# A change to a kernel

A Trainium2 kernel in raw Bass. Each change is traced through the code before it is run; then its result is given, and at the end why.

## The inputs

From the reference program:

~~~python
kernel_name = 'mk_conv_preact_d4_conv_nchw256_r2_aa28fd'
~~~

The reference program's inputs, by name, type and shape:

~~~text
x: float32 [2, 128, 48, 48]
L0_conv_W_cat: float32 [45, 128, 3, 3]
L0_conv_W_scale: float32 [128, 768, 1, 1]
L0_conv_gamma: float32 [128]
L0_conv_beta: float32 [128]
L1_conv_codebook: float32 [8192, 128]
L2_conv_Wk: float32 [1152, 128]
L2_conv_bk: float32 [1152]
L3_conv_off1_w: float32 [18, 128, 3, 3]
L3_conv_off1_b: float32 [18]
L3_conv_dw1: float32 [128, 128, 3, 3]
L3_conv_gn1_s: float32 [128]
L3_conv_gn1_b: float32 [128]
L3_conv_off2_w: float32 [18, 128, 3, 3]
L3_conv_off2_b: float32 [18]
L3_conv_dw2: float32 [128, 128, 3, 3]
L3_conv_gn2_s: float32 [128]
L3_conv_gn2_b: float32 [128]
~~~

## The kernel

This version passes the check below. Parts that the changes do not touch are left out, as marked.

~~~python
from contextlib import ExitStack
import numpy as np
import concourse.bass as bass
from concourse import mybir
P = 128
B, H, W = 2, 48, 48
HW = H * W
N = B * HW
WP = W + 2
HP = H + 2
PADDED = HP * WP
EPS = 1e-5
ROWS = 8
CH = ROWS * W
NCH = H // ROWS
TPC = CH // P
TILES = N // P
DIL = (1, 6, 12, 24, 36)
NB = len(DIL)
TAPS = 9
NG = NB * TAPS
NA = 4 * TAPS
NGP = 64
CODES = 8192
GROUPS = 8
PER = CODES // P // GROUPS
PX = 512
ROW = P + 1
NPX = N // PX
# ... lines 30 to 38 left out
def overlapped(v, half, rows):
    part, row, col = v.ap
    ap = [list(part), [row[0] * (rows - half), 2], [row[0], half], list(col)]
    return bass.AP(tensor=v.tensor, offset=v.offset, ap=ap)
# ... lines 43 to 45 left out
    def sb(self, ctx, name, shape, dt=F32):
        self.n += 1
        return ctx.enter_context(self.nc.sbuf_tensor(f"{name}_{self.n}", shape, dt))
    def ps(self, ctx, name, shape, dt=F32):
# ... lines 50 to 57 left out
    def wait_ge(self, sem, value):
        self.eng.wait_ge(sem, value)
        self.eng.sem_inc(self.spare, 1)
class Chain:
    def __init__(self, eng, sem):
        self.eng, self.sem, self.n = eng, sem, 0
    def __call__(self, ins):
        self.n += 1
        ins.then_inc(self.sem, 1)
        self.eng.wait_ge(self.sem, self.n)
class ImageNorm:
    PS = 2
    def __init__(self, tools, ctx):
        self.stats = tools.sb(ctx, "n_stats", [P, NCH, 6])
        self.mv = tools.sb(ctx, "n_mean_var", [P, 2])
        self.gg = tools.sb(ctx, "n_group", [P, 2])
        self.var = tools.sb(ctx, "n_var", [P, 1])
# ... lines 75 to 77 left out
        self.step = tools.sem(ctx, "norm_step")
# ... lines 79 to 84 left out
    def chained(self, dve, ins):
        self.steps += 1
        ins.then_inc(self.step, 1)
        dve.wait_ge(self.step, self.steps)
    def dve_moments(self, dve, src, wait=lambda q: None):
        for q in range(NCH):
            wait(q)
            last = dve.bn_stats(self.stats[:, q, :], src[:, q * CH:(q + 1) * CH])
        self.chained(dve, last)
        mean, square = self.mv[:, 0:1], self.mv[:, 1:2]
        self.chained(dve, dve.bn_aggr(self.mv[:], self.stats.rearrange("p q s -> p (q s)")))
# ... lines 96 to 100 left out
    def act(self, act, use):
        act.wait_ge(self.var_ready, use + 1)
        act.sqrt(self.tmp[:], self.var[:]).then_inc(self.rooted, 1)
        act.wait_ge(self.affine, use + 1)
    def dve_group(self, dve, use, ps):
        gg, var = self.gg, self.var[:]
# ... lines 107 to 109 left out
        self.chained(dve, dve.tensor_tensor(var, mean, mean, ALU.mult))
        self.chained(dve, dve.scalar_tensor_tensor(var, gg[:, 1:2], EPS, var, ALU.add, ALU.subtract))
        dve.sem_inc(self.var_ready, 1)
    def dve_scale(self, dve, use, gn=None):
        var, tmp, scale, shift = self.var[:], self.tmp[:], self.scale[:], self.shift[:]
# ... lines 115 to 117 left out
        self.chained(dve, dve.scalar_tensor_tensor(tmp, scale, var, scale, ALU.mult, ALU.mult))
# ... lines 119 to 122 left out
        else:
            self.chained(dve, dve.scalar_tensor_tensor(scale, scale, gn[:, 0:1], tmp, ALU.mult, ALU.mult))
            self.chained(dve, dve.tensor_tensor(shift, mean, scale, ALU.mult))
            self.chained(dve, dve.tensor_tensor(shift, gn[:, 1:2], shift, ALU.subtract))
# ... lines 127 to 130 left out
class Depthwise:
    PS = ImageNorm.PS + TAPS
    def __init__(self, tools, ctx, a, x, xpad, gm32):
        self.a, self.x, self.xpad, self.gm32 = a, x, xpad, gm32
# ... lines 135 to 147 left out
    def pe_norm(self, pe, b, ps):
        self.norm.pe(pe, b, self.gm32, ps[:, 0:2])
# ... lines 150 to 155 left out
    def act_norm(self, act, b):
        self.norm.act(act, b)
        to = self.xpad[:, b * PADDED:(b + 1) * PADDED].rearrange("p (r w) -> p r w", w=WP)[:, 1:H + 1, 1:W + 1]
        act.activation(to, self.x[:, b, :].rearrange("p (r w) -> p r w", w=W), ACT.Identity,
# ... lines 160 to 174 left out
    def tap(self, dve, b, k):
        v = self.xpad[:, b * PADDED:(b + 1) * PADDED].rearrange("p (r w) -> p r w", w=WP)
# ... lines 177 to 181 left out
    def half_tap(self, dve, b, h, k, sums):
        v = self.xpad[:, b * PADDED:(b + 1) * PADDED].rearrange("p (r w) -> p r w", w=WP)
        v = v[:, h * H // 2 + k // 3:h * H // 2 + k // 3 + H // 2, k % 3:k % 3 + W]
        xb = self.x[:, b, h * HW // 2:(h + 1) * HW // 2].rearrange("p (r w) -> p r w", w=W)
# ... lines 186 to 191 left out
def begin(nc, tools, x, xpad, gm32, moments, loads):
    with ExitStack() as ctx:
# ... lines 194 to 202 left out
        def _(sp):
            sp.dma_start(x[:, 0, :], loads[0][1][:, 0, :]).then_inc(x_in[0], 16)
            sp.dma_start(gm32, loads[1][1]).then_inc(gm_in, 16)
            sp.dma_start(x[:, 1, :], loads[0][1][:, 1, :]).then_inc(x_in[1], 16)
            for to, array in loads[2:]:
                sp.dma_start(to, array).then_inc(loaded, 16)
            sp.wait_ge(loaded, 16 * len(loads[2:]))
        @block.gpsimd
        def _(pool):
            pool.memset(xpad[:], 0.0).then_inc(zeroed, 1)
        @block.vector
        def _(dve):
            for b in range(B):
# ... lines 216 to 220 left out
                dve.tensor_copy(moments[:, b, :], norm.mv[:])
        @block.tensor
        def _(pe):
            pe.wait_ge(gm_in, 16)
            for b in range(B):
                norm.pe(pe, b, gm32, ps[:])
        @block.scalar
        def _(act):
            for b in range(B):
                norm.act(act, b)
                act.wait_ge(zeroed, 1)
                to = xpad[:, b * PADDED:(b + 1) * PADDED].rearrange("p (r w) -> p r w", w=WP)
                act.activation(to[:, 1:H + 1, 1:W + 1], x[:, b, :].rearrange("p (r w) -> p r w", w=W),
                               ACT.Identity, bias=norm.shift[:], scale=norm.scale[:]).then_inc(applied, 1)
def guidance(nc, tools, xpad, w_guide, ident, ident_b, a_sel, b_sel, wta, wtb, beside):
    SLOTS, M = 2, B * TPC
    with ExitStack() as ctx:
        gps = [tools.ps(ctx, "g_ps", [P, 512])[:, 0:CH] for _ in range(SLOTS)]
        gtp = [tools.ps(ctx, "gt_ps", [P, 512])[:, 0:CH] for _ in range(SLOTS)]
        wap = [tools.ps(ctx, "wa_ps", [P, 1024], BF16)[0:3 * NA, 0:B * CH] for _ in range(SLOTS)]
        wbp = [tools.ps(ctx, "wb_ps", [P, 1024], BF16)[0:3 * TAPS, 0:B * CH] for _ in range(SLOTS)]
        gsb = tools.sb(ctx, "g_sb", [P, SLOTS, CH])
        mx = tools.sb(ctx, "g_max", [P, M * NB])
# ... lines 244 to 251 left out
        step = tools.sem(ctx, "soft_step")
# ... lines 253 to 260 left out
        def _(pool):
            beside.pool(pool)
        @block.sync
        def _(sp):
            beside.sp(sp)
        @block.tensor
        def _(pe):
            def conv(r, s):
                pe.wait_ge(g_saved, r + 1)
                for t in range(TAPS):
                    for b in range(B):
                        at = b * PADDED + r * (ROWS * WP) + (t // 3) * WP + t % 3
                        win = xpad[:, bass.ds(at, ROWS * WP)].rearrange("p (r w) -> p r w", w=WP)[:, :, 0:W]
# ... lines 274 to 276 left out
            def turn(r, s):
                pe.wait_ge(g_saved, SLOTS + r + 1)
                pe.wait_ge(shifted, r + 1)
                for t in range(TPC):
                    mm = pe.transpose(gtp[s][:, t * P:(t + 1) * P], gsb[:, s, t * P:(t + 1) * P], ident)
                mm.then_inc(turned, 1)
            def turn_back(r, s):
                pe.wait_ge(split_done, 1 + r + 1)
                pe.wait_ge(saved, r + 1)
                for b in range(B):
                    for t in range(TPC):
                        w = w3[:, s, B * t + b].rearrange("p k n -> p (k n)")
                        at = slice(b * CH + t * P, b * CH + (t + 1) * P)
# ... lines 290 to 304 left out
        def _(act):
            def save(r, s):
                act.wait_ge(conv_done, r + 1)
                act.wait_ge(turned, r + 1)
                act.copy(gsb[:, s, :], gps[s]).then_inc(g_saved, 1)
# ... lines 310 to 312 left out
            def keep(r, s):
                act.wait_ge(back, SLOTS + r + 1)
                for to, ps in ((wta, wap[s]), (wtb, wbp[s])):
                    cp = act.copy(to.rearrange("p (b n) -> p b n", b=B)[:, :, r * CH:(r + 1) * CH],
# ... lines 317 to 320 left out
            for r in range(SLOTS):
                save(r, r)
            for r in range(NCH):
# ... lines 324 to 326 left out
                if r + SLOTS < NCH:
                    save(r + SLOTS, r % SLOTS)
# ... lines 329 to 331 left out
        def _(dve):
            dve.tensor_copy(ident_b, ident).then_inc(cast, 1)
# ... lines 334 to 338 left out
            for r in range(NCH):
                s = r % SLOTS
                def chained(n, ins):
                    ins.then_inc(step, 1)
                    dve.wait_ge(step, STEPS * r + n)
# ... lines 344 to 346 left out
                chained(1, dve.tensor_reduce(mx[:], g, AX, ALU.max))
                dve.tensor_tensor(e[:, s].rearrange("p (m n) k -> p m n k", m=M), g,
                                  bc(mx.rearrange("p (m n) -> p m n", m=M), TAPS), ALU.subtract).then_inc(shifted, 1)
# ... lines 350 to 358 left out
                chained(6, dve.tensor_tensor(res[:], res[:], high, ALU.subtract))
                chained(7, dve.tensor_copy(mid, res[:]))
                dve.tensor_tensor(low, res[:], mid, ALU.subtract).then_inc(split_done, 1)
# ... lines 362 to 385 left out
                        o["way"] = "pool"
                taps[0]["way"] = "acc"
            ops += taps
    return ops
def pieces(o):
    out = []
    for h in range(o["halves"]):
        start = o["r0"] + (o["n"] - o["half"]) * h
        at = start if h == 0 else o["r0"] + o["half"]
        while at < start + o["half"]:
            to = min(start + o["half"], (at // ROWS + 1) * ROWS)
            out.append((h, at - start, to - at, at, at // ROWS % 2))
            at = to
# ... lines 399 to 413 stand in the diff
        at = max(m for m, o in enumerate(ops) if o["q"] == q and o["i"] == i + 1)
        adds[at if i + 1 < POOLED else ends[q]].append(n)
    with ExitStack() as ctx:
        spread = [tools.ps(ctx, "spread", [P, 2, 512]) for _ in range(SPREADS)]
        yps = tools.ps(ctx, "y_ps", [P, 2, 512])
        buf = {way: [tools.sb(ctx, f"prod_{way}", [P, 2 * ROWS * W]) for _ in range(slots)]
               for way, slots in (("acc", ACCS), ("pool", POOLS), ("pe", DIRECTS))}
        xy_each = tools.sb(ctx, "xy_each", [P, 2 * CH])
        x_flat = x.rearrange("p b n -> p (b n)")
        spread_ready = tools.sem(ctx, "spread_ready")
        prod_ready = tools.sem(ctx, "prod_ready")
        pooled = tools.sem(ctx, "pooled")
        direct_free = tools.sem(ctx, "direct_free")
        acc_free = tools.sem(ctx, "acc_free")
        y_ready = tools.sem(ctx, "y_ready")
        y_free = tools.sem(ctx, "y_free")
# ... lines 430 to 435 left out
        def _(pe):
# ... lines 437 to 439 left out
            with pe.Fori(0, B) as b:
                def spread_op(n):
# ... lines 442 to 444 left out
                    wt, sel, kk = (wta, sel_a, o["i"] * TAPS + o["k"]) if o["i"] < 4 else (wtb, sel_b, o["k"])
                    for h in range(o["halves"]):
                        at = b * HW + (o["r0"] + (o["n"] - half) * h) * W
                        v = wt[:, bass.ds(at, half * W)].rearrange("p (r w) -> p r w", w=W)[:, :, c0:c1]
                        to = spread[n % SPREADS][:, h, 0:half * (c1 - c0)].rearrange("p (r w) -> p r w", r=half)
                        mm = pe.matmul(to, sel[:, kk, :], v, start=True, stop=True)
                    mm.then_inc(spread_ready, 1)
                def start_chunk(q):
                    pe.wait_ge(y_free, b * CHUNKS + q + 1)
                    for j in range(2):
                        v = xpad[:, bass.ds(b * PADDED + ((2 * q + j) * ROWS + 1) * WP, ROWS * WP)]
                        pe.matmul(yps[:, j, 0:CH].rearrange("p (r w) -> p r w", w=W), w_scale[:, 0, :],
                                  v.rearrange("p (r w) -> p r w", w=WP)[:, :, 1:W + 1], start=True, stop=False,
                                  skip_group_check=True)
                def add_op(n, last):
# ... lines 460 to 466 left out
                    for h, hr, rows, row, bank in pieces(o):
                        src = product(n)[:, (h * o["half"] + hr) * cols:(h * o["half"] + hr + rows) * cols]
                        dst = yps[:, bank, 0:CH].rearrange("p (r w) -> p r w", w=W)[
                            :, row % ROWS:row % ROWS + rows, o["c0"]:o["c1"]]
                        mm = pe.matmul(dst, w_scale[:, o["i"] + 1, :], src.rearrange("p (r w) -> p r w", r=rows),
                                       start=False, stop=last, skip_group_check=True)
# ... lines 473 to 475 left out
                begun = -1
                for n in range(M):
                    if n + LAG < M:
                        spread_op(n + LAG)
                    q = ops[n]["q"]
                    for m in adds[n]:
                        if q > begun:
                            start_chunk(q)
                            begun = q
                        add_op(m, last=n == ends[q] and m == adds[n][-1])
                    if n == ends[q]:
                        pe.wait_ge(acc_free, ACCS + b * n_acc + (q + 1) * POOLED)
# ... lines 488 to 493 stand in the diff
                for n, o in enumerate(ops):
                    sem, slots, count = free[o["way"]]
                    dve.wait_ge(sem, slots + b * count + last_use(of_way[n], count, slots) + 1)
                    dve.wait_ge(spread_ready, b * M + n + 1)
                    half, halves, cols = o["half"], o["halves"], o["c1"] - o["c0"]
                    v = xpad[:, bass.ds(b * PADDED + (o["r0"] + o["dy"] + 1) * WP, o["n"] * WP)]
                    v = v.rearrange("p (r w) -> p r w", w=WP)[:, :, o["c0"] + o["dx"] + 1:o["c1"] + o["dx"] + 1]
                    to = product(n)[:, 0:halves * half * cols]
                    w = spread[n % SPREADS]
                    if halves == 1:
                        to = to.rearrange("p (r w) -> p r w", r=half)
                        w = w[:, 0, 0:half * cols].rearrange("p (r w) -> p r w", r=half)
                    else:
                        to = to.rearrange("p (h r w) -> p h r w", h=2, r=half)
# ... lines 508 to 525 stand in the diff
        @block.gpsimd
        def _(pool):
            pool.sem_inc(pooled, POOLS)
            with pool.Fori(0, B) as b:
                acc = None
                for n, o in enumerate(ops):
                    if o["way"] == "acc":
                        acc = product(n).rearrange("p (r w) -> p r w", w=W)
                    if o["way"] != "pool":
                        continue
                    pool.wait_ge(prod_ready, SPREADS + b * M + n + 1)
                    pool.wait_ge(pooled, POOLS + b * n_pool + of_way[n])
                    row, cols = o["r0"] - 2 * ROWS * o["q"], o["c1"] - o["c0"]
                    to = acc[:, row:row + o["n"], o["c0"]:o["c1"]]
                    v = product(n)[:, 0:o["n"] * cols].rearrange("p (r w) -> p r w", w=cols)
# ... lines 541 to 554 stand in the diff
        ident_b = tools.sb(ctx, "ident_b", [P, P], BF16)
        with ExitStack() as ctx:
            sel_a = tools.sb(ctx, "sel_a", [3 * NA, NA, P], BF16)
            sel_b = tools.sb(ctx, "sel_b", [3 * TAPS, TAPS, P], BF16)
            id3a = tools.sb(ctx, "id3a", [3 * NA, NA])
            id3b = tools.sb(ctx, "id3b", [3 * TAPS, TAPS])
            wta = tools.sb(ctx, "wta", [3 * NA, N], BF16)
            wtb = tools.sb(ctx, "wtb", [3 * TAPS, N], BF16)
            begin(nc, tools, x, xpad, gm32, moments,
                  [(x[:], a["x"]), (gm32, a["gm32"]), (ident, a["ident"]), (gm8, a["gm8"]), (id3a[:], a["id3a"]),
                   (id3b[:], a["id3b"]), (w_guide[:], a["w_cat"]), (w_scale[:], a["w_scale"]),
                   (gb[:], a["gamma_beta"])])
            ch, cl, nc2, code_rows = codes
            with ExitStack() as parts:
                guidance(nc, tools, xpad, w_guide, ident, ident_b[:], (sel_a, id3a), (sel_b, id3b), wta, wtb,
# ... lines 570 to 576 stand in the diff
    v = slice(b * HW + (NCH - 2) * CH, (b + 1) * HW)
    at = b * (NCH // 2) + NCH // 2 - 1
    return dve.scalar_tensor_tensor(each, y[:, v], 1.0, x_flat[:, v], ALU.mult, ALU.mult, accum_out=xy[:, at:at + 1])
class Between:
    FIRST = 512
    def __init__(self, tools, ctx, x, y, stats, xy, moments, gb, gm32):
        self.x, self.y, self.stats, self.xy, self.moments, self.gb, self.gm32 = x, y, stats, xy, moments, gb, gm32
        self.mv, self.tmp = tools.sb(ctx, "bn_mv", [P, 2]), tools.sb(ctx, "bn_tmp", [P, B])
        self.s, self.t = tools.sb(ctx, "bn_scale", [P, 1]), tools.sb(ctx, "bn_shift", [P, 1])
# ... lines 586 to 591 stand in the diff
        self.moments_ready = tools.sem(ctx, "x_moments_ready")
        self.group_ready = tools.sem(ctx, "x_group_ready")
        self.group_var = tools.sem(ctx, "x_group_var")
        self.group_rooted = tools.sem(ctx, "x_group_rooted")
        self.affine = tools.sem(ctx, "z_affine")
        self.high = tools.sem(ctx, "first_high")
# ... lines 598 to 608 stand in the diff
        chain(last_moments(dve, self.x, self.y, self.stats, self.xy, each, 1))
# ... lines 610 to 623 stand in the diff
        chain(dve.scalar_tensor_tensor(one, s, mv[:, 1:2], s, ALU.mult, ALU.mult))
        chain(dve.tensor_scalar(one, one, -0.5, 1.5, ALU.mult, ALU.add))
        chain(dve.scalar_tensor_tensor(s, s, self.gb[:, 0:1], one, ALU.mult, ALU.mult))
        chain(dve.tensor_tensor(t, mv[:, 0:1], s, ALU.mult))
        chain(dve.tensor_tensor(t, self.gb[:, 1:2], t, ALU.subtract))
# ... lines 629 to 635 stand in the diff
        first = self.x[:, 0:self.FIRST]
        chain(dve.scalar_tensor_tensor(first, self.y[:, 0:self.FIRST], s, first, ALU.mult, ALU.add))
        gmean, gsquare = self.gg[:, :, 0], self.gg[:, :, 1]
        dve.wait_ge(self.group_ready, 1)
        chain(dve.tensor_copy(self.gg.rearrange("p b m -> p (b m)"), ps))
        chain(dve.tensor_tensor(var, gmean, gmean, ALU.mult))
        chain(dve.scalar_tensor_tensor(var, gsquare, EPS, var, ALU.add, ALU.subtract))
        dve.sem_inc(self.group_var, 1)
        chain(dve.tensor_scalar(self.first_shift[:], gmean, t, -1.0, ALU.subtract, ALU.mult))
        dve.wait_ge(self.group_rooted, 1)
        chain(dve.reciprocal(scale, tmp))
        chain(dve.tensor_tensor(tmp, scale, scale, ALU.mult))
        chain(dve.tensor_tensor(tmp, tmp, var, ALU.mult))
# ... lines 649 to 654 left out
        dve.tensor_tensor(zl, z, zh, ALU.subtract).then_inc(self.low, 1)
        chain(dve.scalar_tensor_tensor(self.shift[:], gmean, -1.0, scale, ALU.mult, ALU.mult))
        dve.sem_inc(self.shifts, 1)
    def pe(self, pe, ps):
        pe.wait_ge(self.moments_ready, 1)
        pe.matmul(ps, self.gm32, self.mom.rearrange("p b m -> p (b m)"), start=True, stop=True)\
# ... lines 661 to 663 left out
    def act(self, act, zh):
        act.wait_ge(self.var_ready, 1)
        act.sqrt(self.tmp[:, 0:1], self.mv[:, 1:2]).then_inc(self.rooted, 1)
        act.wait_ge(self.group_var, 1)
        act.sqrt(self.tmp[:], self.var[:]).then_inc(self.group_rooted, 1)
        act.wait_ge(self.affine, 1)
        act.activation(zh, self.x[:, 0:self.FIRST], ACT.Identity, bias=self.first_shift[:, 0:1],
                       scale=self.scale[:, 0:1]).then_inc(self.high, 1)
    def pool(self, pool, early, places):
        rest, x, y = self.rest, self.x, self.y
        cuts = [(self.FIRST, HW, 0), (HW, early, 1), (early, N, 1)]
# ... lines 675 to 691 left out
        for a, c, b in cuts:
            z, zh, zl = places(a, c)
            pool.tensor_tensor(zl, z, zh, ALU.subtract).then_inc(rest, 1)
    DONE = 12
class CodeSplit:
    SLOTS = 2
    def __init__(self, nc, tools, ctx, a, ch, cl):
        self.a, self.ch, self.cl = a, ch, cl
        self.ct = tools.sb(ctx, "codes_t", [P, self.SLOTS, PER * P])
# ... lines 701 to 703 left out
    def sp(self, sp):
        for g in range(GROUPS):
# ... lines 706 to 709 left out
    def pool(self, pool):
        for g in range(GROUPS):
            s = g % self.SLOTS
            pool.wait_ge(self.ct_in[s], 16 * (g // self.SLOTS + 1))
            pool.tensor_copy(self.ch[g], self.ct[:, s, :]).then_inc(self.high, 1)
            pool.wait_ge(self.high, g + 1)
            pool.tensor_tensor(self.cl[g], self.ct[:, s, :], self.ch[g], ALU.subtract).then_inc(self.low, 1)
class CodeRows:
    SLOTS = 2
    def __init__(self, nc, tools, ctx, a, nc2, code_rows):
        self.a, self.nc2, self.code_rows = a, nc2, code_rows
        self.cn = tools.sb(ctx, "codes_n", [P, self.SLOTS, PER, ROW])
        self.junk = tools.sb(ctx, "squares", [P, PER, P])
        self.c2 = tools.sb(ctx, "c2", [P, GROUPS * PER])
        self.cn_in = [tools.sem(ctx, "codes_n_in") for _ in range(self.SLOTS)]
        self.squared = tools.sem(ctx, "squared")
        self.appended = tools.sem(ctx, "half_norms_appended")
        self.halved = tools.sem(ctx, "halved")
        self.stored = tools.sem(ctx, "code_rows_stored")
    def sp(self, sp):
        def store(g):
            sp.wait_ge(self.appended, g + 1)
            sp.dma_start(self.code_rows[g * P:(g + 1) * P, :], self.cn[:, g % self.SLOTS].rearrange("p j c -> p (j c)"))\
                .then_inc(self.stored, 16)
        for g in range(GROUPS):
            s = g % self.SLOTS
            if g >= self.SLOTS:
                store(g - self.SLOTS)
                sp.wait_ge(self.stored, 16 * (g - self.SLOTS + 1))
            rows = self.a["codes"][g * P:(g + 1) * P, :].rearrange("r (j c) -> r j c", c=P)
            sp.dma_start(self.cn[:, s, :, 0:P], rows).then_inc(self.cn_in[s], 16)
# ... lines 741 to 757 stand in the diff
CORNERS = 4
JOBS = 2 * B
ITILES = TILES // B
OFF_COLS, OFF_PARTS = 32, 4
EARLY = -(-HW // PX)
def carve(region, sizes):
    at, out = 0, []
    for n in sizes:
        out.append(region[:, at:at + n])
        at += n
    return out
def code_views(region):
    high, low = [], []
    for g in range(GROUPS):
        pair, n = region[:, g // 2 * 2 * PER * P:(g // 2 + 1) * 2 * PER * P], PER * P // 2
# ... lines 773 to 775 left out
def finale(nc, tools, a, code_rows, x, xpad, ident, gm32, gm8, nc2, depthwise, between, places, out):
    PXT, STEPS = PX // P, GROUPS // 2
    NPR = 2 * PER
# ... lines 779 to 784 left out
    LAST = [max(j for j in range(k - NPR, k) if SLOT[j % NPR] == SLOT[k]) for k in range(NPR)]
    QUAD = CORNERS * P
    M = ITILES * TAPS
# ... lines 788 to 790 left out
    HALVES = [slice(h * HW // 2, (h + 1) * HW // 2) for h in range(2)]
    L0 = EARLY + 1
    region_code, region_lead, region_early, region_max, region_late = places
    ch, cl = code_views(region_code)
# ... lines 795 to 797 left out
    x_flat = x.rearrange("p b n -> p (b n)")
# ... lines 799 to 804 left out
    with ExitStack() as ctx:
        y0 = tools.sb(ctx, "y_first", [P, HW])
        m0, m1, runs = carve(region_max, [PXT * GROUPS * P] * 2 + [4 * PX])
# ... lines 808 to 810 left out
        z_late, zt, zq, delta, c0, c1 = carve(region_late, [PX * (NPX - EARLY), PXT * ROW, PX, PX, PER * ROW, PER * ROW])
# ... lines 812 to 816 left out
        fine = tools.sb(ctx, "fine", [P, PXT, PER])
# ... lines 818 to 820 left out
        pos, low, entry, side, wt0, wt1, ix0, ix1, base, wo0, wo1, off_sum, bo0, bo1, gn0, gn1, osb, xt = carve(
            region_lead, [2 * M, 2 * M, M, 4 * M, CORNERS * M, CORNERS * M, M, M, 2 * M,
                          TAPS * OFF_COLS, TAPS * OFF_COLS, 2 * TAPS, 1, 1, 2, 2, CH, NCH * CH])
# ... lines 824 to 828 left out
        xc = tools.sb(ctx, "x_chunk", [P, CH])
        gathered = TAPS * QUAD
        t0, t1 = carve(region_code[:, 2 * gathered:], [3 * P] * 2)
        tap1, y1 = carve(region_max[:, gathered:], [TAPS * P, HW])
        y1_quads = y1[:, 0:4 * QUAD]
        last_cand = [c0, c1, region_late[:, 0:PER * ROW], tap1[:, 0:PER * ROW]]
        quads = [r[:, at:at + gathered].rearrange("p (k q) -> p k q", k=TAPS) for r, at in (
            (region_early, 0), (region_code, 0), (region_code, gathered), (region_max, 0), (region_late, 0))]
        SLOTS = len(quads)
# ... lines 838 to 861 left out
        table = [nc.dram_tensor(f"corners{j}", [TABLE_PAD + HW, CORNERS, P], F32).ap() for j in range(JOBS)]
# ... lines 863 to 869 left out
        otp = xtp = lead_ps[:, 0:CH].rearrange("p (t n) -> p t n", t=TPC)
        off_lead, off_ps = lead_ps[:, 0:CH], score[0][:, 0:CH]
        tap_sums = sums_ps[:, 0:HW // 2]
        wps = score[1][:, PX - TPC * TAPS * CORNERS:PX]
        tps = [s[:, 0:3 * P] for s in score[2:5]]
        yps = turn_ps[:, 0, :]
# ... lines 876 to 923 left out
        loads = [(base, a["base"][:, 0:ITILES].rearrange("p t k -> p (t k)")), (off_sum, a["off_sum"])] + [
            (to[s], a[f"{name}{s + 1}"]) for s in range(2)
            for to, name in ((w_off, "w_off"), (b_off, "b_off"), (gn, "gn"))]
# ... lines 927 to 929 left out
        def search_steps(step):
            for n in range(NPX):
                for s in range(STEPS):
                    step(n, s)
# ... lines 934 to 988 left out
        def inner(b):
            return xpad[:, b * PADDED:(b + 1) * PADDED].rearrange("p (r w) -> p r w", w=WP)[:, 1:H + 1, 1:W + 1]
        def window(b, r, t):
            at = b * PADDED + r * (ROWS * WP) + (t // 3) * WP + t % 3
            return xpad[:, at:at + ROWS * WP].rearrange("p (r w) -> p r w", w=WP)[:, :, 0:W]
        @block.tensor
        def _(pe):
            def turn(S, h):
                pe.wait_ge(dve_took, BY_DVE * (S + 1) - 1 + h)
                pe.wait_ge(kept, 2 * S + h)
                for u in range(PXT):
                    mm = pe.transpose(turn_ps[:, u, :], run[S % 2][h][:, u * P:(u + 1) * P], ident)
                mm.then_inc(turned, 1)
            def turn_z(n):
                pe.wait_ge(delta_ready, n)
                z = chunk_of(z_early, z_late, n - 1)
                for u in range(PXT):
                    mm = pe.transpose(z_ps[:, u, :], z[:, u * P:(u + 1) * P], ident)
                mm.then_inc(zt_turned, 1)
            def turn_zq(n):
                pe.wait_ge(zq_in, 16 * PXT * n)
                for u in range(PXT):
                    mm = pe.transpose(z_ps[:, u, :], zq[:, u, :], ident)
                mm.then_inc(zq_turned, 1)
            def turn_x(c):
                pe.wait_ge(chunk_ready, NCH)
                pe.wait_ge(x_saved, 1 + c)
                for t in range(TPC):
                    at = (TPC * c + t) * P
                    mm = pe.transpose(xtp[:, t, :], y0[:, at:at + P], ident)
                mm.then_inc(x_turned, 1)
            def offset_conv(j, r, to):
                for t in range(TAPS):
                    g = t % OFF_PARTS
                    mm = pe.matmul(to[g * OFF_COLS:(g + 1) * OFF_COLS, :], w_off[j // B][:, t, :], window(j % B, r, t),
# ... lines 1024 to 1032 left out
            def prepare(j, r, part):
                C = chunk_no(j, r)
                if part == "x":
# ... lines 1036 to 1038 left out
                    for t in range(TPC):
                        mm = pe.transpose(xtp[:, t, :], xc[:, t * P:(t + 1) * P], ident)
# ... lines 1041 to 1051 left out
            def lead(n, s, k):
# ... lines 1053 to 1057 left out
                if at == (1, 0, 3):
                    norm_.pe(pe, 0, gm32, lead_ps[:, 0:ImageNorm.PS])
# ... lines 1060 to 1067 left out
            def step(n, s):
                S = n * STEPS + s
                if S == STEPS:
                    pe.wait_ge(between.rest, between.DONE)
                for k in range(NPR):
                    last = LAST[k]
                    if last >= BY_ACT:
                        pe.wait_ge(dve_took, BY_DVE * S + last - BY_ACT + 1)
                    elif last >= 0:
                        pe.wait_ge(act_took, BY_ACT * S + last + 1)
                    elif S:
                        pe.wait_ge(dve_took, BY_DVE * S + last + 1)
# ... lines 1080 to 1082 left out
                    pe.matmul(o, ch[g][:, w], high, start=True, stop=False)
                    pe.matmul(o, ch[g][:, w], low_, start=False, stop=False)
                    pe.matmul(o, cl[g][:, w], high, start=False, stop=True).then_inc(score_ready, 1)
# ... lines 1086 to 1092 left out
            def norm(m):
                norm_.pe(pe, m, gm32 if m < B else gm8, nps)
            def tile(j, r, u):
# ... lines 1096 to 1098 left out
                for g in range(3):
# ... lines 1100 to 1102 left out
                    for k in range(3):
                        for c in range(CORNERS):
                            mm = pe.matmul(tps[g][:, k * P:(k + 1) * P],
                                           quad(T, 3 * g + k)[:, c * P:(c + 1) * P], ident,
# ... lines 1107 to 1110 left out
                for g in range(3):
                    pe.wait_ge(turn_saved, 3 + 3 * T + g + 1)
                    for k in range(3):
                        mm = pe.matmul(yps, w_tap[j // B][:, 3 * g + k, :], turned_x[g][:, k * P:(k + 1) * P],
# ... lines 1115 to 1150 left out
            between.pe(pe, gps[:, 0:2 * B])
            search_steps(step)
# ... lines 1153 to 1155 left out
        def _(act):
            def sum_products(n, u):
                act.wait_ge(multiplied, PXT * (n - 1) + u + 1)
                for j in range(PER):
                    v = cand_of(n, u)[:, j * ROW:(j + 1) * ROW]
                    act.activation(v, v, ACT.Identity, accum_out=fine[:, u, j:j + 1]).then_inc(summed, 1)
            def keep(S, h):
# ... lines 1163 to 1167 left out
                act.copy(maxima[n % 2][:, :, g * P:(g + 1) * P], turn_ps[:]).then_inc(kept, 1)
            def keep_z(n):
                act.wait_ge(zt_turned, n)
                act.copy(zt[:, :, 0:P], z_ps[:]).then_inc(zt_ready, 1)
            def normalize(m, src, to, func):
                for h in range(2):
                    v = src[:, HALVES[h]]
                    if to is None:
                        to_h = v
                    else:
                        v = v.rearrange("p (r w) -> p r w", w=W)
                        to_h = to[:, h * H // 2:(h + 1) * H // 2, :]
# ... lines 1180 to 1185 left out
            def save_x(c):
                act.wait_ge(x_turned, c + 2)
                act.copy(xt[:, c * CH:(c + 1) * CH], lead_ps[:, 0:CH]).then_inc(x_saved, 1)
# ... lines 1189 to 1214 left out
            def step(n, s):
                S = n * STEPS + s
                if S == STEPS:
                    act.wait_ge(between.rest, between.DONE)
                if S >= 2:
                    act.wait_ge(turned, 2 * (S - 1))
                for k in range(BY_ACT):
                    m = (2 * s + k) * PER
                    act.wait_ge(score_ready, NPR * S + k + 1)
                    act.activation(run[s % 2][k], score[SLOT[k]], ACT.Identity, bias=nc2[:, m:m + 1])\
# ... lines 1225 to 1243 left out
            def prepare(j, r, part):
                C = chunk_no(j, r)
                if part == "x":
                    at = j % B * PADDED + (r * ROWS + 1) * WP + 1
                    v = xpad[:, at:at + ROWS * WP].rearrange("p (r w) -> p r w", w=WP)[:, :, 0:W]
                    act.wait_ge(x_turned, C + 1)
                    act.wait_ge(relued, 2 * (j + 1))
                    act.copy(xc.rearrange("p (r w) -> p r w", w=W), v).then_inc(chunk_ready, 1)
                    act.wait_ge(x_turned, C + 2)
                    act.wait_ge(stored, stored_by(j - 1))
                    act.copy(xt[:, r * CH:(r + 1) * CH], xtp.rearrange("p t c -> p (t c)")).then_inc(x_saved, 1)
# ... lines 1255 to 1262 left out
            def tile(j, r, u):
                T = tile_no(j, r, u)
                for g in range(3):
                    act.wait_ge(turn_done, 3 * TPC + 3 * T + g + 1)
                    act.wait_ge(mixed, 3 * T + g + 1)
                    act.copy(turned_x[g], tps[g]).then_inc(turn_saved, 1)
# ... lines 1269 to 1271 left out
                act.copy(y[j % B][:, (TPC * r + u) * P:(TPC * r + u + 1) * P], yps).then_inc(y_saved, 1)
# ... lines 1273 to 1306 left out
            between.act(act, zh_early[:, 0:PX])
            search_steps(step)
# ... lines 1309 to 1311 left out
        def _(dve):
            apart = Apart(dve, dve_spare)
            chain = Chain(dve, corner_step)
# ... lines 1315 to 1321 left out
            def fine_find(n, u):
                apart.wait_ge(summed, PER * (PXT * (n - 1) + u + 1))
# ... lines 1324 to 1330 left out
            def name_code(n, u):
                dve.wait_ge(sel_step, 2 * (PXT * (n - 1) + u + 1))
                dve.scalar_tensor_tensor(code[:, u:u + 1], block_id[:, u, 0:1], float(PER), fine_id[:, u, 0:1],
                                         ALU.mult, ALU.add).then_inc(coded, 1)
            def subtract_z(n):
                dve.wait_ge(zq_turned, 1 + n)
                dve.wait_ge(x_added, 1 + 2 * (n - 1))
                dve.tensor_tensor(delta, z_ps.rearrange("p u c -> p (u c)"), chunk_of(z_early, z_late, n - 1),
                                  ALU.subtract).then_inc(delta_ready, 1)
# ... lines 1340 to 1358 left out
            def weigh(j, r, rows):
# ... lines 1360 to 1362 left out
                chain(dve.tensor_tensor(p, p, low[:, v], ALU.subtract))
# ... lines 1364 to 1382 left out
            def multiply(n, u):
# ... lines 1384 to 1387 left out
                zb = zt[:, u, :].unsqueeze(1).to_broadcast([P, PER, ROW])
                dve.tensor_tensor(v, v, zb, ALU.mult).then_inc(multiplied, 1)
            def add(n):
# ... lines 1391 to 1394 left out
                dve.tensor_tensor(x_flat[:, at], x_flat[:, at], delta, ALU.add).then_inc(x_added, 1)
# ... lines 1396 to 1439 left out
            def step(n, s):
                S = n * STEPS + s
                if S == STEPS:
                    dve.wait_ge(between.rest, between.DONE)
                for k in range(BY_ACT, NPR):
                    m = (2 * s + k % 2) * PER + k // 2
# ... lines 1446 to 1451 left out
                    dve.scalar_tensor_tensor(r, score[SLOT[k]], nc2[:, m:m + 1], r,
# ... lines 1453 to 1526 left out
            between.dve(dve, gps[:, 0:2 * B], y0[:, 0:2 * CH], z_early[:, 0:PX], zh_early[:, 0:PX], zl_early[:, 0:PX])
            search_steps(step)
# ... lines 1529 to 1531 left out
        def _(pool):
            apart = Apart(pool, pool_spare)
            def gather(n, u):
# ... lines 1535 to 1539 left out
                elif u >= 2:
                    apart.wait_ge(summed, PER * (PXT * c + u - 1))
                else:
                    apart.wait_ge(coded, PXT * c)
                off = bass.IndirectOffsetOnAxis(block_id[:, u, 0:1], 0)
                pool.indirect_dma_start(cand_of(n, u), None, code_rows, off).then_inc(cand_sem(n, u)[0], 16)
                if n == NPX:
                    return
                pool.tensor_scalar(block_code[:, u:u + 1], block_id[:, u, 0:1], float(PER), None, ALU.mult)\
                    .then_inc(block_coded, 1)
            def multiply(n, u):
# ... lines 1551 to 1554 left out
                zb = zt[:, u, :].unsqueeze(1).to_broadcast([P, PER, ROW])
                pool.tensor_tensor(v, v, zb, ALU.mult).then_inc(multiplied, 1)
            def fetch(n, u):
# ... lines 1558 to 1566 left out
                pool.indirect_dma_start(zq[:, u, :], None, a["codes"].rearrange("r (j c) -> (r j) c", c=P),
                                        bass.IndirectOffsetOnAxis(code[:, u:u + 1], 0)).then_inc(zq_in, 16)
            def add(n):
# ... lines 1570 to 1573 left out
                pool.tensor_tensor(x_flat[:, at], x_flat[:, at], delta, ALU.add).then_inc(x_added, 1)
            def step(n, s):
                if not n:
                    return
                last = n == NPX - 1
                if last and s == 0:
                    rows(APART, range(5))
                if s == 1:
                    gather(n, 0)
                    if last:
# ... lines 1584 to 1588 left out
                if s == 2:
                    gather(n, 2)
                    if last:
# ... lines 1592 to 1597 left out
                if s == STEPS - 1:
                    fetch(n, 2)
                    fetch(n, 3)
                    if last:
# ... lines 1602 to 1613 left out
            def rows(T, taps=range(TAPS)):
# ... lines 1615 to 1619 left out
                for k in taps:
                    at = t * TAPS + k
                    pool.indirect_dma_start(quad(T, k), None, table[j].rearrange("n s c -> n (s c)"),
                                            bass.IndirectOffsetOnAxis(index[j % B][:, at:at + 1], 0))\
# ... lines 1624 to 1644 left out
            between.pool(pool, EARLY * PX, z_places)
            pool.memset(zeros, 0.0).then_inc(zeroed, 1)
            search_steps(step)
# ... lines 1648 to 1653 left out
        def _(sp):
            depthwise.sp(sp)
            sp.wait_ge(zeroed, 1)
            for to, array in loads:
                sp.dma_start(to, array).then_inc(loaded, 16)
            for j in range(JOBS):
                flat = table[j].rearrange("n s c -> n (s c)")
                sp.dma_start(flat[0:TABLE_PAD, :], zeros).then_inc(ends_stored, 16)
                sp.dma_start(flat[HW:HW + TABLE_PAD, :], zeros).then_inc(ends_stored, 16)
            sp.wait_ge(ends_stored, 16 * 2 * JOBS)
            def store(j, r, rows):
                flat = table[j].rearrange("n s c -> n (s c)")
                for s in range(CORNERS):
                    at = TABLE_PAD + r * CH - (s // 2 * W + s % 2)
                    to = flat[at:at + rows * CH, s * P:(s + 1) * P].rearrange("(t p) c -> p t c", p=P)
                    v = xt[:, r * CH:(r + rows) * CH]
                    sp.dma_start(to, v.rearrange("p (t c) -> p t c", c=P)).then_inc(stored, 16)
# ... lines 1671 to 1676 left out
            sp.wait_ge(summed, PER * PXT * NPX)
# ... lines 1678 to 1688 left out
def program(nc, a, out):
    tools = Tools(nc)
    with ExitStack() as ctx:
        x = tools.sb(ctx, "x", [P, B, HW])
        xpad = tools.sb(ctx, "xpad", [P, B * PADDED + WP])
        ident = tools.sb(ctx, "ident", [P, P])[:]
        gm32 = tools.sb(ctx, "gm32", [P, P])[:]
        gm8 = tools.sb(ctx, "gm8", [P, P])[:]
        depthwise = Depthwise(tools, ctx, a, x, xpad, gm32)
        code_region = tools.sb(ctx, "code_region", [P, 10240])
        lead_region = tools.sb(ctx, "lead_region", [P, 7080])
        nc2 = tools.sb(ctx, "nc2", [P, GROUPS * PER])[:]
        gb = tools.sb(ctx, "gamma_beta", [P, 2])
        xy = tools.sb(ctx, "xy_sums", [P, N // CH // 2])
        moments = tools.sb(ctx, "in_moments", [P, B, 2])
        stats = tools.sb(ctx, "y_stats", [P, N // CH, 6])
# ... lines 1705 to 1715 stand in the diff
    f = np.float32
    t = np.ascontiguousarray
    def taps(w):
        return t(w.reshape(w.shape[0], P, TAPS).transpose(1, 2, 0))
    n = np.arange(N).reshape(TILES, P).T % HW
    k = np.arange(TAPS)
    base = np.stack([(n // W)[:, :, None] - 1 + k // 3, (n % W)[:, :, None] - 1 + k % 3], -1)
    base = base.reshape(P, TILES, 2 * TAPS)
    return {
        "x": t(i["x"].reshape(B, P, HW).transpose(1, 0, 2)),
        "w_cat": t(np.pad(taps(i["L0_conv_W_cat"]), ((0, 0), (0, 0), (0, NGP - NG)))),
        "w_scale": t(i["L0_conv_W_scale"].reshape(P, NB + 1, P).transpose(2, 1, 0)),
        "gamma_beta": t(np.stack([i["L0_conv_gamma"], i["L0_conv_beta"]], 1)),
        "codes_t": t(i["L1_conv_codebook"].reshape(GROUPS, P, PER, P).transpose(3, 0, 2, 1))
        .reshape(P, GROUPS, PER * P),
        "codes": i["L1_conv_codebook"].reshape(CODES // PER, PER * P),
# ... lines 1732 to 1740 left out
        "ident": np.eye(P, dtype=f),
        "gm32": np.kron(np.eye(32), np.full((4, 4), 1 / 4)).astype(f),
        "gm8": np.kron(np.eye(8), np.full((16, 16), 1 / 16)).astype(f),
# ... lines 1744 to 1746 left out
def kernel(**inputs):
# ... lines 1748 to 1753 left out
    out = nc.dram_tensor("out", [P, B, HW], F32, kind="ExternalOutput").ap()
# ... lines 1755 to 1757 left out
~~~

## The check

Each version is built for the chip and then run in the instruction-level simulator with its race detector on. The run must end, and the outputs must be finite and agree with the reference within bounds. A version can fail by a data race, a semaphore race, a deadlock, NaN or inf, wrong values, a read of memory that it has not written, or a refusal by the build. The simulator fills memory that was never written with NaN and refuses most reads of bytes that still belong to an earlier tile. The race detector takes semaphore waits and drains, with what follows from them, as order. Queue order serves between TensorE's matmuls and transposes, except in the row-tile case below; on another engine it does not order a compute instruction's write after an earlier compute instruction's read, whatever the distance. It also counts as data races, when nothing orders them, two engines on one PSUM bank and 32-partition quadrant, reads included; two matmuls from different row tiles of one tiling mode into one bank and quadrant; and two Pool instructions in which different Q7 cores both read or both write the same 16 partitions, the cores being counted from each operand's start partition. A wait on an engine's compute instruction covers its earlier compute instructions. Most reads of SBUF or PSUM bytes last written under another tensor's name are refused, padding included.

## Change 1, to the kernel above

~~~diff
--- before.py
+++ after.py
@@ -399,15 +399,16 @@
     return out
 def last_use(m, count, slots):
     return m - slots if m >= slots else max(j for j in range(count) if j % slots == m % slots) - count
-def branches(nc, tools, x, xpad, wta, wtb, sel_a, sel_b, w_scale, y, stats, xy, beside):
+def branches(nc, tools, x, xpad, wta, wtb, sel_a, sel_b, w_scale, y, stats, xy, between, beside):
     SPREADS, LAG, ACCS, POOLS, DIRECTS = 3, 3, POOLED, 5, 4
     ops = branch_ops()
     M, CHUNKS = len(ops), H // (2 * ROWS)
     ways = {way: [n for n, o in enumerate(ops) if o["way"] == way] for way in ("acc", "pool", "pe")}
     of_way = {n: m for ns in ways.values() for m, n in enumerate(ns)}
     n_acc, n_pool, n_pe = (len(ways[way]) for way in ("acc", "pool", "pe"))
-    STATS_AT = 12
     ends = [max(n for n, o in enumerate(ops) if o["q"] == q) for q in range(CHUNKS)]
+    LATE_STATS = [(0, 0, ends[0] + 22), (0, 1, ends[0] + 30), (0, 2, ends[0] + 38),
+                  (1, 2, ends[2] - 6), (1, 0, ends[2] - 4), (1, 1, ends[2] - 3)]
     adds = [[n] if o["way"] == "pe" else [] for n, o in enumerate(ops)]
     for n in ways["acc"]:
         q, i = ops[n]["q"], ops[n]["i"]
@@ -488,6 +489,14 @@
                         pe.sem_inc(y_ready, 1)
         @block.vector
         def _(dve):
+            def chunk_moments(b, q, j):
+                if j < 2:
+                    at = b * NCH + 2 * q + j
+                    dve.bn_stats(stats.rearrange("p q s -> p (q s)")[:, bass.ds(at * 6, 6)], y[:, bass.ds(at * CH, CH)])
+                else:
+                    at = b * HW + 2 * q * CH
+                    dve.scalar_tensor_tensor(xy_each[:], y[:, bass.ds(at, 2 * CH)], 1.0, x_flat[:, bass.ds(at, 2 * CH)],
+                                             ALU.mult, ALU.mult, accum_out=xy[:, bass.ds(b * CHUNKS + q, 1)])
             dve.sem_inc(prod_ready, SPREADS)
             free = {"acc": (acc_free, ACCS, n_acc), "pool": (pooled, POOLS, n_pool), "pe": (direct_free, DIRECTS, n_pe)}
             with dve.Fori(0, B) as b:
@@ -508,18 +517,12 @@
                         w = w[:, :, 0:half * cols].rearrange("p h (r w) -> p h r w", r=half)
                         v = overlapped(v, half, o["n"])
                     dve.tensor_tensor(to, w, v, ALU.mult).then_inc(prod_ready, 1)
-                    if o["q"] and n == ends[o["q"] - 1] + STATS_AT:
-                        dve.wait_ge(y_free, 1 + b * CHUNKS + o["q"])
-                        for j in range(2):
-                            at = b * NCH + 2 * (o["q"] - 1) + j
-                            dve.bn_stats(stats.rearrange("p q s -> p (q s)")[:, bass.ds(at * 6, 6)],
-                                         y[:, bass.ds(at * CH, CH)])
-                        at = b * HW + 2 * (o["q"] - 1) * CH
-                        dve.scalar_tensor_tensor(xy_each[:], y[:, bass.ds(at, 2 * CH)], 1.0,
-                                                 x_flat[:, bass.ds(at, 2 * CH)], ALU.mult, ALU.mult,
-                                                 accum_out=xy[:, bass.ds(b * CHUNKS + o["q"] - 1, 1)])
+                    for q, j, at in LATE_STATS:
+                        if n == at:
+                            dve.wait_ge(y_free, 1 + b * CHUNKS + q + 1)
+                            chunk_moments(b, q, j)
             dve.wait_ge(y_free, 1 + CHUNKS)
-            last_moments(dve, x_flat, y, stats, xy, xy_each[:], 0)
+            between.dve_early(dve, last_moments(dve, x_flat, y, stats, xy, xy_each[:], 0))
         @block.sync
         def _(sp):
             beside.sp(sp)
@@ -541,14 +544,19 @@
                     pool.tensor_tensor(to, to, v, ALU.add).then_inc(pooled, 1)
         @block.scalar
         def _(act):
+            def save(m):
+                act.wait_ge(y_ready, m + 1)
+                to = y[:, m * 2 * CH:(m + 1) * 2 * CH].rearrange("p (h n) -> p h n", h=2)
+                act.copy(to, yps[:, :, 0:CH]).then_inc(y_free, 1)
             act.sem_inc(y_free, 1)
-            beside.act(act)
-            with act.Fori(0, B) as b:
-                for q in range(CHUNKS):
-                    act.wait_ge(y_ready, b * CHUNKS + q + 1)
-                    to = y[:, bass.ds(b * HW + q * 2 * CH, 2 * CH)].rearrange("p (h n) -> p h n", h=2)
-                    act.copy(to, yps[:, :, 0:CH]).then_inc(y_free, 1)
-def layer0(nc, tools, a, x, xpad, gm32, gm8, ident, codes, y, stats, xy, moments, gb):
+            for g in range(GROUPS - 1):
+                beside.act_group(act, g)
+            save(0)
+            beside.act_group(act, GROUPS - 1)
+            beside.act_all(act)
+            for m in range(1, B * CHUNKS):
+                save(m)
+def layer0(nc, tools, a, x, xpad, gm32, gm8, ident, codes, y, stats, xy, moments, gb, between):
     with ExitStack() as ctx:
         w_guide = tools.sb(ctx, "w_guide", [P, TAPS, NGP])
         w_scale = tools.sb(ctx, "w_scale", [P, NB + 1, P])
@@ -570,7 +578,7 @@
                          CodeSplit(nc, tools, parts, a, ch, cl))
             with ExitStack() as parts:
                 beside = CodeRows(nc, tools, parts, a, nc2, code_rows)
-                branches(nc, tools, x, xpad, wta, wtb, sel_a, sel_b, w_scale, y, stats, xy, beside)
+                branches(nc, tools, x, xpad, wta, wtb, sel_a, sel_b, w_scale, y, stats, xy, between, beside)
 def last_moments(dve, x_flat, y, stats, xy, each, b):
     for q in range(NCH - 2, NCH):
         dve.bn_stats(stats[:, b * NCH + q, :], y[:, b * HW + q * CH:b * HW + (q + 1) * CH])
@@ -586,6 +594,7 @@
         self.ymv, self.mom, self.gg = (tools.sb(ctx, name, [P, B, 2]) for name in ("y_moments", "x_moments", "x_group"))
         self.cov, self.prod, self.var, self.scale, self.shift, self.first_shift = (
             tools.sb(ctx, name, [P, B]) for name in ("cov", "cov_prod", "x_var", "z_scale", "z_shift", "first_shift"))
+        self.var_x = tools.sb(ctx, "x_own_var", [P, B])
         self.step = tools.sem(ctx, "between_step")
         self.var_ready = tools.sem(ctx, "bn_var_ready")
         self.rooted = tools.sem(ctx, "bn_rooted")
@@ -598,11 +607,21 @@
         self.low = tools.sem(ctx, "first_low")
         self.shifts = tools.sem(ctx, "z_shifts")
         self.rest = tools.sem(ctx, "z_rest")
+    EARLY_STEPS = 4
+    def dve_early(self, dve, last):
+        chain = Chain(dve, self.step)
+        mx, qx, var_x = self.moments[:, :, 0], self.moments[:, :, 1], self.var_x[:]
+        chain(last)
+        chain(dve.bn_aggr(self.ymv[:, 0, :], self.stats[:, 0:NCH, :].rearrange("p q s -> p (q s)")))
+        chain(dve.tensor_tensor(var_x, mx, mx, ALU.mult))
+        chain(dve.tensor_tensor(var_x, qx, var_x, ALU.subtract))
     def dve(self, dve, ps, each, z, zh, zl):
         chain = Chain(dve, self.step)
+        chain.n = self.EARLY_STEPS
         s, t, mv, tmp, var, cov, prod, scale = (v[:] for v in (
             self.s, self.t, self.mv, self.tmp, self.var, self.cov, self.prod, self.scale))
-        mx, qx = self.moments[:, :, 0], self.moments[:, :, 1]
+        var_x = self.var_x[:]
+        mx = self.moments[:, :, 0]
         my, vy = self.ymv[:, :, 0], self.ymv[:, :, 1]
         mean, square = self.mom[:, :, 0], self.mom[:, :, 1]
         xy = self.xy.rearrange("p (b q) -> p b q", b=B)
@@ -610,14 +629,11 @@
         chain(dve.bn_aggr(mv, self.stats.rearrange("p q s -> p (q s)")))
         chain(dve.tensor_scalar(mv[:, 1:2], mv[:, 1:2], EPS, None, ALU.add))
         dve.sem_inc(self.var_ready, 1)
-        for b in range(B):
-            chain(dve.bn_aggr(self.ymv[:, b, :], self.stats[:, b * NCH:(b + 1) * NCH, :].rearrange("p q s -> p (q s)")))
+        chain(dve.bn_aggr(self.ymv[:, 1, :], self.stats[:, NCH:, :].rearrange("p q s -> p (q s)")))
         chain(dve.tensor_tensor(cov, xy[:, :, 0], xy[:, :, 1], ALU.add))
         chain(dve.tensor_tensor(cov, cov, xy[:, :, 2], ALU.add))
         chain(dve.scalar_tensor_tensor(prod, mx, 2.0, my, ALU.mult, ALU.mult))
         chain(dve.scalar_tensor_tensor(cov, cov, 2.0 / HW, prod, ALU.mult, ALU.subtract))
-        chain(dve.tensor_tensor(prod, mx, mx, ALU.mult))
-        chain(dve.tensor_tensor(prod, qx, prod, ALU.subtract))
         dve.wait_ge(self.rooted, 1)
         one = tmp[:, 0:1]
         chain(dve.reciprocal(s, one))
@@ -629,7 +645,7 @@
         chain(dve.tensor_scalar(mean, mx, t, None, ALU.add))
         chain(dve.scalar_tensor_tensor(mean, my, s, mean, ALU.mult, ALU.add))
         chain(dve.scalar_tensor_tensor(var, vy, s, cov, ALU.mult, ALU.add))
-        chain(dve.scalar_tensor_tensor(var, var, s, prod, ALU.mult, ALU.add))
+        chain(dve.scalar_tensor_tensor(var, var, s, var_x, ALU.mult, ALU.add))
         chain(dve.tensor_tensor(square, mean, mean, ALU.mult))
         chain(dve.tensor_tensor(square, var, square, ALU.add))
         dve.sem_inc(self.moments_ready, 1)
@@ -741,17 +757,17 @@
         for g in range(GROUPS - self.SLOTS, GROUPS):
             store(g)
         sp.wait_ge(self.stored, 16 * GROUPS)
-    def act(self, act):
-        for g in range(GROUPS):
-            s = g % self.SLOTS
-            act.wait_ge(self.cn_in[s], 16 * (g // self.SLOTS + 1))
-            if g:
-                act.wait_ge(self.squared, PER * g)
-            for j in range(PER):
-                act.activation(self.junk[:, j, :], self.cn[:, s, j, 0:P], ACT.Square,
-                               accum_out=self.c2[:, g * PER + j:g * PER + j + 1]).then_inc(self.squared, 1)
-            act.wait_ge(self.squared, PER * (g + 1))
-            act.mul(self.cn[:, s, :, P], self.c2[:, g * PER:(g + 1) * PER], -0.5).then_inc(self.appended, 1)
+    def act_group(self, act, g):
+        s = g % self.SLOTS
+        act.wait_ge(self.cn_in[s], 16 * (g // self.SLOTS + 1))
+        if g:
+            act.wait_ge(self.squared, PER * g)
+        for j in range(PER):
+            act.activation(self.junk[:, j, :], self.cn[:, s, j, 0:P], ACT.Square,
+                           accum_out=self.c2[:, g * PER + j:g * PER + j + 1]).then_inc(self.squared, 1)
+        act.wait_ge(self.squared, PER * (g + 1))
+        act.mul(self.cn[:, s, :, P], self.c2[:, g * PER:(g + 1) * PER], -0.5).then_inc(self.appended, 1)
+    def act_all(self, act):
         act.mul(self.nc2, self.c2[:], -0.5).then_inc(self.halved, 1)
         act.wait_ge(self.halved, 1)
 TABLE_PAD = W + 1
@@ -1705,11 +1721,11 @@
         code_rows = nc.dram_tensor("code_rows", [CODES // PER, PER * ROW], F32).ap()
         ch, cl = code_views(code_region[:])
         y = lead_region[:, 0:N]
-        layer0(nc, tools, a, x, xpad, gm32, gm8, ident, (ch, cl, nc2, code_rows), y, stats, xy, moments, gb)
+        between = Between(tools, ctx, x.rearrange("p b n -> p (b n)"), y, stats, xy, moments, gb, gm32)
+        layer0(nc, tools, a, x, xpad, gm32, gm8, ident, (ch, cl, nc2, code_rows), y, stats, xy, moments, gb, between)
         early_region = tools.sb(ctx, "early_region", [P, 5120])
         max_region = tools.sb(ctx, "max_region", [P, 10240])
         late_region = tools.sb(ctx, "late_region", [P, 5652])
-        between = Between(tools, ctx, x.rearrange("p b n -> p (b n)"), y, stats, xy, moments, gb, gm32)
         finale(nc, tools, a, code_rows, x, xpad, ident, gm32, gm8, nc2, depthwise, between,
                (code_region[:], lead_region[:], early_region[:], max_region[:], late_region[:]), out)
 def layouts(i):
~~~

### Trace

1. The hunks in order.
 - `branches` gains `between`. `STATS_AT` becomes `LATE_STATS`, six (q, j, at) entries.
 - DVE gains `chunk_moments` (reads `y`, `x_flat`; writes `stats`, `xy_each`, `xy`).
 - The old statistics block in the loop goes. Single pieces go in, each behind a `y_free` wait, and the last call is wrapped in `between.dve_early`.
 - ACT: the Fori is unrolled to `save(m)`, and `save(0)` moves before code group 7.
 - `layer0` passes `between` through.
 - `Between`: new `var_x` [P, B], `EARLY_STEPS = 4`, `dve_early`; in `dve`, `chain.n` starts at 4, the image 0 `bn_aggr` and two `prod` steps leave, and `var_x` replaces `prod`.
 - `CodeRows.act` is split into `act_group` and `act_all`.
 - `program` builds `Between` before `layer0`.

2. Do all entries of `LATE_STATS` fire? CHUNKS = 48/16 = 3. `branch_ops` is mostly left out. Counting taps that meet the image for 16-row chunks: chunk 0 has 9+9+9+6+6 = 39, chunk 1 has 9+9+9+9+3 = 39, chunk 2 has 39. If no taps are merged, ends are 38, 77, 116, and the entries fall at 60, 68, 76, 110, 112, 113, all below M = 117. Merging could move them, but `ends[0] + 38` leaves the list only if chunks 1 and 2 together have fewer than 38 ops. The printed lines do not suggest that.

3. Coverage. Pairs (0,0), (0,1), (0,2), (1,0), (1,1), (1,2) each occur once. With `at = b * NCH + 2 * q + j`, image 0 writes stats rows 0 to 3 and image 1 writes 6 to 9. `xy` columns are 0, 1 and 3, 4. Image 0's rows 4, 5 and column 2 come from `last_moments(..., 0)`; image 1's rows 10, 11 and column 5 from `last_moments(..., 1)` in `dve`. All 12 rows and 6 columns are written, under the same names.

4. Is `y` saved before each read? `y_free` is 1 from `act.sem_inc(y_free, 1)` and rises by 1 per save, so save(m) brings it to m + 2. The wait `1 + b * CHUNKS + q + 1` for b=0, q=0 is 2, which is save(0). For b=1, q=1 it is 6, which is save(4), the chunk with m = 3+1. The final wait `1 + CHUNKS` = 4 is save(2), image 0's last chunk. Every read has its writer's completion. Increments come from one engine in order, so no wait can be met by a different source.

5. Addresses of `save`: old `b * HW + q * 2 * CH` = 2304b + 768q; new `m * 2 * CH` = 768m with m = 3b + q. They are equal; m = 5 ends at 4608 = N. `yps` spans two banks read by ACT; PE writes them again only after `pe.wait_ge(y_free, b * CHUNKS + q + 1)`. For q=1 of image 0 that is 2, which is save(0). The bank handover closes there.

6. Can the ACT order deadlock? Groups 0 to 6 wait on `cn_in`, loaded by SP, which waits only on `appended` and `stored`. Group 7's load needs store(5), so `appended` 6, given by group 5. `save(0)` waits `y_ready` 1, whose chain is PE, DVE and Pool; none waits for code group 7. DVE's first `y_free` wait stands 22 ops after chunk 0's last product, so the products that chunk needs are already issued.

7. The wait for chunk 1 at `ends[2] - 6`: PE's `y_ready` for chunk 1 comes at its iteration n = ends[1], whose printed needs are products up to ends[1] and Pool's additions into them. The lookahead `spread_op(n + LAG)` reuses slot (n+3)%3, so its needs also lie at or before op n. DVE is past those. Save(1) also needs group 7 and `act_all`, which depend on SP and ACT's own `squared` and `halved`. No cycle appears. `add_op`'s leading lines are left out but unchanged.

8. Splitting `CodeRows.act`: group 6 ends at `squared` 56, and group 7 begins with `wait_ge(squared, PER * 7)` = 56, then ends at 64. `junk` and `c2` keep their waits. `act_all` reads all of `c2` after group 7's wait on 64. The save between groups touches neither buffer nor semaphore.

9. `xy_each` is written by several DVE instructions. Does the shorter gap before `last_moments` expose them? The buffer is never read, so no write-after-read exists. For write after write: op M-1 waits on its spread, and the slot reuse needs product M-4 consumed; the (1,2) write is issued after op M-7, earlier than op M-4. That product's completion covers it. Lines of `spread_op` holding the wait are left out, but the `prod_ready` seed of `SPREADS` fits this protocol. The `stats` and `xy` pieces are disjoint.

10. `dve_early`: `chain(last)` attaches to the returned `scalar_tensor_tensor` and waits for 1, which covers the two preceding `bn_stats`. Rows 0 to 3 are older still. `bn_aggr` over `stats[:, 0:NCH, :]` then waits 2, `mx*mx` waits 3, and `qx - var_x` waits 4. The Trainium skill's Vector page warns that same-engine read-after-write needs a semaphore; each dependent step has one. `moments` was written in `begin`, an earlier block, and its norm outputs are consumed long before.

11. Does the count continue? `EARLY_STEPS = 4` equals the four calls. `dve` then begins with `chain(last_moments(..., 1))`, waiting 5. `self.step` is one semaphore held by the same object, now created before `layer0`. No printed line clears it. The continuation closes.

12. Values: old `prod` was qx − mx², exactly the new `var_x`, and the final line adds it with the same scale. `prod` still gets 2·mx·my for `cov`, as `chain(dve.scalar_tensor_tensor(prod, mx, 2.0, my, ...))` remains. `ymv[:, 0]` comes from `dve_early` and `ymv[:, 1]` from the retained `bn_aggr` over `stats[:, NCH:, :]`, before `my` is read. The removed steps carried no waits other consumers need; `var_ready`, `moments_ready` and the rest stay in place.

13. Legality and space: all new DVE operands start at partition 0 in SBUF, float32; `var_x` is [P, 2] like `mx`. `Between`'s tensors, small [P, 1] to [P, B, 2] pieces, now live during `layer0`, and `finale` gains only 8 bytes before any padding. The full total cannot be formed from the printed lines. Twelve semaphores now live earlier, but they were needed anyway.

14. Weighing: the riskiest new access is the `bn_aggr` of image 0 in `dve_early`, together with its continued step count; `chain(last)` and `chain.n = self.EARLY_STEPS` close it. The late reads of `y` are closed by `dve.wait_ge(y_free, 1 + b * CHUNKS + q + 1)`. What remains is the unseen op list and unseen space total, neither of which points to a fault. The forecast is a pass.

Verdict before the run: it passes the check (chance of passing: 88 in 100).

### Result

The version passed the check.

## Why change 1 passed

A near version failed with a data race:

~~~text
RaceCondition: Single-core race (core 0)
WRITE(xy_each_146) without proper synchronization with prior op WRITE(xy_each_146) which is DVE instruction #334, but this WRITE is only synchronized with DVE instructions through #333.
[cut]
~~~

From that version to this one:

~~~diff
--- before.py
+++ after.py
@@ -409,5 +409,5 @@
     ends = [max(n for n, o in enumerate(ops) if o["q"] == q) for q in range(CHUNKS)]
     LATE_STATS = [(0, 0, ends[0] + 22), (0, 1, ends[0] + 30), (0, 2, ends[0] + 38),
-                  (1, 0, ends[2] - 6), (1, 1, ends[2] - 4), (1, 2, ends[2] - 3)]
+                  (1, 2, ends[2] - 6), (1, 0, ends[2] - 4), (1, 1, ends[2] - 3)]
     adds = [[n] if o["way"] == "pe" else [] for n, o in enumerate(ops)]
     for n in ways["acc"]:
~~~

The closest call is the scratch tensor `xy_each`. `chunk_moments` with j = 2 writes it, and `last_moments(dve, x_flat, y, stats, xy, xy_each[:], 0)` writes it again after the loop. The checker, as its message shows, does not take two DVE writes to the same bytes as ordered by the queue; completion must reach the later write through a wait or an explicit drain.

With three spread slots, the spread of the last op, M-1, follows the completion of product M-4, which reads the same spread slot. So `dve.wait_ge(spread_ready, b * M + n + 1)` at that op covers DVE instructions through product M-4, and nothing later. PE's own wait is on a left-out line. `dve.wait_ge(y_free, 1 + CHUNKS)` asks for 4, the save of image 0's last chunk, and adds nothing here.

In the near version `(1, 2, ends[2] - 3)` put the `xy_each` write directly after product M-4. The message fits: covered through #333, likely that product, and #334, likely the `xy_each` write, is one too late. The message names the tensor, but its pair is likely rather than named. `(1, 2, ends[2] - 6)` issues the write after product M-7, inside the cover. The piece now at `ends[2] - 3` is a `bn_stats`, which writes `stats` only. The old code wrote `xy_each` 12 ops into the chunk, far earlier.

On a chip. No chip run of this version is shown, and a pass in the simulator leaves that open.

The trace in hindsight. Step 9 decided it: product M-4 is the last one covered, and the (1, 2) write follows product M-7. The near version's message, covered through #333 but not #334, matches that bound by one instruction.

Step 14 ranks the `bn_aggr` chain as the riskiest new access, while the near version's run points to `xy_each`, which step 9 had closed.

Step 2 rested on the left-out op list, steps 7 and 9 on left-out waits in `add_op` and `spread_op`, and step 13 on a space total that cannot be formed. The pass settles the build, the space and the absence of a deadlock in the simulator.

To carry over. When DVE statistics that write a shared scratch tensor are moved towards the end of a loop, count which DVE instruction the waits before the next write to it cover, and issue the scratch write no later than that one, or put a wait for the scratch write's completion or an explicit drain between the two writes.
